# A change to a kernel

A Trainium2 kernel in raw Bass. Each change is traced through the code before it is run; then its result is given, and at the end why.

## The inputs

From the reference program:

~~~python
kernel_name = 'mk_conv_seq_d2_conv_nhwc256_r2_77eefb'
~~~

The reference program's inputs, by name, type and shape:

~~~text
x: float32 [2, 128, 128, 128]
L0_conv_n1_g: float32 [128]
L0_conv_n1_b: float32 [128]
L0_conv_n2_g: float32 [128]
L0_conv_n2_b: float32 [128]
L0_conv_w1: float32 [2, 8, 16, 16]
L0_conv_b1: float32 [2, 8, 16]
L0_conv_w2: float32 [2, 8, 16, 16]
L0_conv_b2: float32 [2, 8, 16]
L0_conv_mw1: float32 [128, 512]
L0_conv_mb1: float32 [512]
L0_conv_mw2: float32 [512, 128]
L0_conv_mb2: float32 [128]
L1_conv_n1_g: float32 [128]
L1_conv_n1_b: float32 [128]
L1_conv_n2_g: float32 [128]
L1_conv_n2_b: float32 [128]
L1_conv_w1: float32 [2, 8, 16, 16]
L1_conv_b1: float32 [2, 8, 16]
L1_conv_w2: float32 [2, 8, 16, 16]
L1_conv_b2: float32 [2, 8, 16]
L1_conv_mw1: float32 [128, 512]
L1_conv_mb1: float32 [512]
L1_conv_mw2: float32 [512, 128]
L1_conv_mb2: float32 [128]
~~~

## The kernel

This version passes the check below. Parts that the changes do not touch are left out, as marked.

~~~python
from contextlib import ExitStack
import numpy as np
import concourse.bass as bass
from concourse import mybir
F32 = mybir.dt.float32
F32R = mybir.dt.float32r
I32 = mybir.dt.int32
ALU = mybir.AluOpType
ACT = mybir.ActivationFunctionType
P = 128
IMAGES, LAYERS = 2, 2
H = W = C = 128
HALF = C // 2
BLOCK = 16
QUART = HALF // 2
BLOCKS = QUART // BLOCK
LATENT = 4 * C
CHUNKS = LATENT // P
KWS = W // 2
ROWS = 4
TILES = H // ROWS
TOK = ROWS * W
GROUP = 4
CGROUPS = C // GROUP
BATCHES = KWS // GROUP
UNITS = 2 * BATCHES + 2
LN_EPS = 1e-5
LAM = 0.01
DC = float(np.sqrt(H * W))
THIRD = float(np.sqrt(3 / 8))
MAGIC = float(0x5F3759DF - 2 ** 22 - 2 ** 30)
STEPS = [(layer, image) for layer in range(LAYERS) for image in range(IMAGES)]
LAG = 2
PAIRS = TILES // 2
RS = PAIRS + 1
Z_POOL = TILES - 2
BATCH = (2, 4, 4, 5, 5, 5, 4, 3)
PRO_POOL = (0, 2, 2, 2, 2, 3, 1, 1)
PRO_ACT = (2, 2, 2, 3, 3, 2, 2, 1)
CHAIN = 10
MASKS = 4 * BLOCKS
EVEN = KWS + 1
FOLD_E, FOLD_O = EVEN, P - EVEN + KWS // 2
MASK_AT = 7 * P + FOLD_E + FOLD_O
CONSTS = MASK_AT + MASKS
PB = 8
R_DVE = 20
EARLY = 13
SOON = 24
V_DVE = SOON // 2 + 2
V_ACT = CGROUPS - V_DVE
R_POOL0 = TILES - R_DVE
ROW0_BATCH = 4
Z_DVE0 = TILES - sum(PRO_ACT) - sum(PRO_POOL)
SPEC_IN, VEC_IN = 16 * 13, 16 * 5
PAIRED = UNITS // 2
EDGE_PAIR = 4
RAW_IN = MLP_IN = 16 * 2
X_CREDIT = 2
HELD = TILES - 1
HELD_BANK = (6, 7, 0, 2)
def row_of():
    h = np.arange(P)
    h[:HALF], h[HALF] = np.arange(1, HALF + 1), 0
    return h
def dft_constants():
    n = np.arange(P, dtype=np.float64)
    h = row_of().astype(np.float64)
    turn = 2 * np.pi / P
    scale = 1 / np.sqrt(P)
    k = np.arange(EVEN, dtype=np.float64)
    cos = np.cos(turn * np.outer(n, k)) * scale
    sin = np.sin(turn * np.outer(n, k)) * scale
    fw = np.stack([cos[:, :KWS], -sin[:, :KWS]], 2)
    fw[:, 0, 1] = cos[:, KWS]
    ks = np.concatenate([[0, KWS], np.arange(2, KWS, 2), np.arange(1, KWS, 2)])
    fh = np.concatenate([np.cos(turn * np.outer(h, ks)), np.sin(turn * np.outer(h, ks[2:]))], 1) * scale
    k_of = np.concatenate([ks, -ks[2:]])
    fold_e, fold_o = fh[:HALF, :EVEN].copy(), fh[:HALF, P - FOLD_O:].copy()
# ... lines 80 to 82 left out
    folds = np.tile(np.concatenate([fold_e, fold_o], 1), (2, 1))
# ... lines 84 to 97 left out
    def __init__(self, eng, sem):
        self.eng, self.sem, self.base, self.trip, self.n = eng, sem, 0, None, 0
    def add(self, ins):
        ins.then_inc(self.sem, 1)
        self.n += 1
    def settle(self):
        at = self.base + self.n
        self.eng.wait_ge(self.sem, at if self.trip is None else self.trip * self.per + at)
    def enter(self, trip, per, first):
        self.base, self.n, self.trip, self.per = self.base + self.n - first * per, 0, trip, per
    def leave(self, end):
        assert self.n == self.per, self.n
        self.base, self.n, self.trip = self.base + end * self.per, 0, None
def afno(nc, x, consts, params, out):
    ctx = ExitStack()
    with ctx:
        top = [(nc.sbuf_base + 63) // 64 * 64]
        def at(name, shape, offset, dtype=F32):
            return nc.alloc_sbuf_tensor_at(name, shape, dtype, offset=offset)
        def size(shape):
            return int(np.prod(shape[1:])) * 4
        def sb(name, shape, dtype=F32):
            offset = top[0]
            top[0] = (offset + size(shape) + 31) // 32 * 32
            return at(name, shape, offset, dtype)
        def sem(name):
            return ctx.enter_context(nc.semaphore(name))
# ... lines 125 to 137 left out
        def rows_of(s):
            return paired[s % 2]
        def spec_of(s):
            return spectra[(s + 1) % 2]
        def folded_of(s):
            return folded[(s + 1) % 2]
        def y_of(s):
            return columns_of[s % 2]
        def v_of(s):
            return paired[(s + 1) % 2]
        def resid_of(s):
            return arena[s % 2]
        cst = sb("cst", [P, CONSTS])
        FW, FH, IH, DE, DO, IDENT, REVERSE = (cst[:, i * P:(i + 1) * P] for i in range(7))
        FOLDS = tuple(cst[:, 7 * P + a:7 * P + b] for a, b in ((0, FOLD_E), (FOLD_E, FOLD_E + FOLD_O)))
# ... lines 153 to 177 left out
        osb = at("osb", [P, 2, GROUP, P], o); o += size(osb.shape)
# ... lines 179 to 204 left out
        ps = ctx.enter_context(nc.psum_tensor("ps", [P, 8, 512], F32))
        between = nc.dram_tensor("between", [IMAGES, H, W, C], F32).ap()
        aside = nc.dram_tensor("aside", [IMAGES, TILES, W, ROWS, C], F32).ap()
# ... lines 208 to 212 left out
        st_pro, z_dve, z_act, z_pool, gz_done, r_done, r_dve = (
            sem(n) for n in ("st_pro", "z_dve", "z_act", "z_pool", "gz_done", "r_done", "r_dve"))
        s1_mm, a_act, a_dve = (sem(n) for n in ("s1_mm", "a_act", "a_dve"))
        s2_mm, m1_mm, m2_mm = sem("s2_mm"), sem("m1_mm"), sem("m2_mm")
        g_out, o_out, v_out, y_done = (sem(n) for n in ("g_out", "o_out", "v_out", "y_done"))
# ... lines 218 to 223 left out
        f1_mm, gelu_out, f2_mm, x_out, mb2_done, z_new = (
            sem("f1_mm"), sem("gelu_out"), sem("f2_mm"), sem("x_out"), sem("mb2_done"), sem("z_new"))
# ... lines 226 to 234 left out
        def tile_of(j, r):
            t = 2 * j + r // 2
            return t * -1 + (TILES - 1) if r % 2 else t
        def rows(dram, h0, n):
            return dram[bass.ds(h0, n), :, :].rearrange("h w c -> w h c")
        def transfers(sp, dram, tile, j, r, done, row0, store):
            last = isinstance(j, int) and 4 * j + r == TILES - 1
            h0 = tile_of(j, r) * ROWS + (1 if r % 2 == 0 or last else 0)
            whole = [(rows(dram, h0, ROWS - last), tile[:, 1:] if last else tile, done)]
            if last:
                whole.append((rows(dram, 0, 1), tile[:, 0:1], row0))
            for far, near, signal in whole:
                sp.dma_start(far if store else near, near if store else far).then_inc(signal, 16)
# ... lines 248 to 267 left out
        def spectrum_of(n):
            return n if isinstance(n, int) and n < 2 else n - 2
        def place(c):
            return c % HALF, c // HALF
        def evict_a(copy, s, q, g, cg, r):
            dst = spec_of(s)[:, :, q, g ^ q, :, bass.ds(GROUP * cg, GROUP)]
            return copy(dst, ps[:, 2 + r].rearrange("p (i k r) -> p k r i", i=GROUP, r=2))
        def pairs(row):
            return row.rearrange("p (t e) -> p t e", e=2)
        def zrow(s, h):
            return rows_of(s)[:, :, bass.ds(h, 1), :].rearrange("p t h e -> p t (h e)")
        RESID_IN = (16 * 4, 16 * 4, 16 * (TILES - 8))
        def by_row(tile):
            return tile.rearrange("p h (t e) -> p h t e", e=2)
        def ztile(s, h0):
            return rows_of(s)[:, :, bass.ds(h0, ROWS), :].rearrange("p t h e -> p h t e")
        def zplace(j, r):
            return (2 * j + r // 2 + TILES // 2) * ROWS if r % 2 else tile_of(j, r) * ROWS
        def gains(g):
            return pairs(g).unsqueeze(1).to_broadcast([P, ROWS, C // 2, 2])
        def evict_v(copy, s, cg, r):
            n = GROUP // 2
            return copy(v_of(s)[:, bass.ds(n * cg, n), :, :], ps[:, r].rearrange("p (t e h) -> p t h e", t=n, e=2))
        def load_weights(eng, p):
            for g in range(2):
                for r in range(2):
                    own_rows = slice(HALF * g + QUART * r, HALF * g + QUART * (r + 1))
                    turn = slice(None, None, -1 if r else 1)
                    for w, q0, q1, h in ((1, 0, 2, g), (0, 0, 1, g), (0, 1, 2, 1 - g)):
                        given_rows = slice(QUART * h, QUART * (h + 1))
                        eng.dma_start(wraw[own_rows, w, :, q0:q1], p["blocks"][given_rows, w, turn, q0:q1]).then_inc(
                            spec_in, 16)
            b2 = p["b2"].unsqueeze(0).to_broadcast([P, 2, 2, HALF])
            eng.dma_start(b2rep[:, :, :, :], b2).then_inc(spec_in, 16)
        @block.sync
        def _(sp):
            def load_vectors(layer):
                p = params[layer]
                halves = p["vectors"].rearrange("(r g i) v q -> g r i v q", r=2, g=2)
                for g in range(2):
                    own_rows = slice(HALF * g, HALF * (g + 1))
                    sp.dma_start(vectors[own_rows, 0:3, :], halves[g]).then_inc(vec_in, 16)
                    sp.dma_start(swapped[own_rows, :, :], halves[1 - g]).then_inc(vec_in, 16)
                sp.dma_start(betarow[0:1, :], p["n1_b"]).then_inc(vec_in, 16)
            def load_gain(layer):
                sp.dma_start(gain1[:, :], params[layer]["n1_g"].to_broadcast([P, C])).then_inc(gain_in, 16)
            def load_raw(layer):
                sp.dma_start(mw1raw[:, :], params[layer]["mw1"]).then_inc(raw_in, 16)
                sp.dma_start(columns[:, :], params[layer]["columns"]).then_inc(raw_in, 16)
            def load_mlp(layer):
                p = params[layer]
                sp.dma_start(mw2[:, layer], p["mw2"].rearrange("(m k) c -> k m c", m=CHUNKS)).then_inc(mlp_in, 16)
                sp.dma_start(mb2rep[:, :], p["mb2"].to_broadcast([P, C])).then_inc(mlp_in, 16)
            def load_first(b, a, n, h):
                sp.dma_start(first[:, a:a + n, :], rows(source[0], h, n)).then_inc(x_in[b], 16)
# ... lines 323 to 334 left out
            def slot_of(t):
                return 2 * t if t < TILES // 2 else 2 * (TILES - 1 - t) + 1
            turns = sorted(range(TILES), key=lambda t: t if t < R_DVE else 2 * (t - R_DVE) + 1)
            for t in turns:
                if t < R_DVE:
                    sp.wait_ge(r_dve, t + 1)
                else:
                    sp.wait_ge(r_done, t - R_DVE + 1)
                sp.dma_start(aside[0, slot_of(t)], first[:, ROWS * t:ROWS * t + ROWS, :]).then_inc(
                    early_st if t < EARLY else late_st, 16)
            def put_aside(s, j, r):
                sp.wait_ge(r_done, R_POOL0 + TILES * s + 4 * j + r + 1)
                to = aside[(s + 1) % 2, bass.ds(4 * j + r, 1)].rearrange("t w h c -> w (t h) c")
                sp.dma_start(to, gz[:, r]).then_inc(gz_st[r], 16)
            for s, (layer, _) in enumerate(STEPS):
# ... lines 350 to 359 left out
                if s % IMAGES == 0:
                    load_raw(layer)
                sp.wait_ge(y_done, (UNITS + 1) * (s + 1))
                if s % IMAGES == 0:
                    load_mlp(layer)
# ... lines 365 to 368 left out
                def load(j, r):
                    sp.wait_ge(r_done, R_POOL0 + TILES * s + 4 * j + r - 3)
                    transfers(sp, source[s + 1], xnext[:, r], j, r, xn_in[r], row0_in, False)
                def load_last():
                    for r in (2, 3):
                        transfers(sp, source[s + 1], xlast[:, r - 2], TILES // 4 - 1, r, last_in, row0_in, False)
                def store(j, r):
                    sp.wait_ge(x_out, X_CREDIT + TILES * s + 4 * j + r + 1)
                    transfers(sp, target[s], xout[:, r % 2], j, r, x_st[r % 2], row0_st, True)
# ... lines 378 to 413 left out
        def _(pe):
# ... lines 415 to 427 left out
            def evicted(s, cg):
                if s == 0:
                    pe.wait_ge(a_act, cg + 1)
                else:
                    pe.wait_ge(a_dve, CGROUPS * (s - 1) + cg + 1)
# ... lines 433 to 466 left out
            def dft_h(s, n, units=(0,)):
                if s:
                    g = spectrum_of(n + units[-1])
                    if g >= 2:
                        pe.wait_ge(g_out, 2 * BATCHES * s + g - 1)
                    for i in range(GROUP):
                        for o in range(2):
                            for u in units:
                                q = (n + u) % 2
                                for x in range(2):
                                    own_rows = slice(HALF * x, HALF * x + HALF)
                                    cols = slice(HALF * (x ^ q), HALF * (x ^ q) + HALF)
                                    dst = slice(P * i, P * i + EVEN) if o == 0 else slice(P * (i + 1) - FOLD_O, P * (i + 1))
                                    mm = pe.matmul(ps[cols, q, dst],
                                                   folded_of(s)[own_rows, GROUP * (g // 2) + i, o, q].rearrange(
                                                       "p r c -> p (r c)"),
                                                   FOLDS[o][own_rows], start=(i == 0 and o == 0), stop=True,
                                                   skip_group_check=True)
                    mm.then_inc(s2_mm, len(units))
                    return
                for u in units:
                    whole_dft_h(s, n + u)
            def whole_dft_h(s, n):
                g, q = spectrum_of(n), n % 2
                b = g // 2
                if g >= 2:
                    pe.wait_ge(g_out, 2 * BATCHES * s + g - 1)
                for i in range(GROUP):
                    mm = pe.matmul(ps[:, q, P * i:P * i + P],
                                   spec_of(s)[:, GROUP * b + i, q].rearrange("p g r c -> p (g r c)"), FH,
                                   start=True, stop=True)
                mm.then_inc(s2_mm, 1)
            def mix1(s, p):
                alone = p == 1
                if not alone:
                    pe.wait_ge(g_out, 2 * BATCHES * s + spectrum_of(2 * p + 1) + 1)
                if p:
                    pe.wait_ge(o_out, UNITS * s + 2 * p)
                def quarters(j0, j1, depth, src, dst, kind, start=False):
                    for q in range(2):
                        for g in range(2):
                            own_rows = slice(HALF * g + depth[0], HALF * g + depth[1])
                            cols = slice(HALF * (g ^ q), HALF * (g ^ q) + HALF)
                            to = ps[cols, 2 + q].rearrange("p (j k) -> p j k", j=GROUP)[:, j0:j1]
                            mm = pe.matmul(to[:, :, dst[0]:dst[1]], w1s[own_rows, kind, q].rearrange("p r c -> p (r c)"),
                                           gsb[own_rows, q, j0:j1, src[0]:src[1]], start=start, stop=True,
                                           skip_group_check=True)
                    return mm
                def sums(j0, j1, depth, even, plus, minus, start=False):
                    quarters(j0, j1, depth, (0, EVEN), (0, EVEN), even, start)
                    quarters(j0, j1, depth, (2, EVEN), (EVEN, P), even)
                    quarters(j0, j1, depth, (EVEN, P), (2, EVEN), plus)
                    return quarters(j0, j1, depth, (EVEN, P), (EVEN, P), minus)
                if alone:
                    mm = sums(0, 1, (QUART, HALF), 1, 3, 0, True)
                elif p:
                    mm = sums(0, GROUP, (0, HALF), 0, 1, 2, True)
                else:
                    sums(1, GROUP, (0, HALF), 0, 1, 2, True)
                    sums(0, 1, (0, QUART), 0, 1, 2)
                    for q in range(2):
                        mm = pe.matmul(ps[:, 2 + q, 0:1], IDENT, dcbias[:, q:q + 1], start=False, stop=True,
                                       skip_group_check=True)
                mm.then_inc(m1_mm, 2)
            def mix2(s, p):
                kws = 1 if p == 1 else GROUP
                if s == 0 and p == 1:
                    pe.wait_ge(r_dve, R_DVE)
                if p >= 2:
                    pe.wait_ge(v_out, UNITS * s + 2 * p - 2)
                for q in range(2):
                    pe.wait_ge(o_out, UNITS * s + 2 * p + q + 1)
                    for i in range(kws):
                        at_ = GROUP * HALF * q + HALF * i
                        for c in range(2):
                            for g in range(2):
                                own_rows, k = slice(HALF * g, HALF * (g + 1)), slice(HALF * c, HALF * (c + 1))
                                mm = pe.matmul(ps[k, 4 + 2 * (p % 2) + g, at_:at_ + HALF], osb[own_rows, q, i, k],
                                               w2s[own_rows, q].rearrange("p r c -> p (r c)"), start=True, stop=True)
                mm.then_inc(m2_mm, 2)
            def filter_(s):
                for cg in (CGROUPS // 2 - 2, CGROUPS // 2 - 1):
                    evicted(s, cg)
                pe.wait_ge(x_out, X_CREDIT + TILES * s - (s > 0))
                dft_h(s, 0)
                for cg in (CGROUPS - 2, CGROUPS - 1):
                    evicted(s, cg)
                dft_h(s, 1)
                pe.wait_ge(spec_done, 1 + s // IMAGES)
                mix1(s, 0)
                dft_h(s, 4, (0, 1))
                for p in range(PAIRED):
                    if p + 1 < PAIRED:
                        mix1(s, p + 1)
                    if p == EDGE_PAIR + 1:
                        pe.wait_ge(y_done, (UNITS + 1) * s + 2 * EDGE_PAIR + 2)
                    mix2(s, p)
                    if p == EDGE_PAIR:
                        edges(s)
                    if p + 3 < PAIRED:
                        dft_h(s, 2 * p + 6, (0, 1))
                if s:
                    fc1_held(s, 0)
                    fc1_held(s, 1)
                else:
                    pe.wait_ge(v_out, UNITS * s + UNITS - 2)
                    keep_warm(8, 6)
            def edges(s):
                pe.wait_ge(t_edge, s + 1)
                pe.wait_ge(v_out, UNITS * s + 2 * EDGE_PAIR)
                for i, m in enumerate((REVERSE, IDENT)):
                    mm = pe.matmul(ps[:, 6, 0:2 * C], m, tedge[:, i].rearrange("p k c -> p (k c)"),
                                   start=(i == 0), stop=(i == 1))
                mm.then_inc(x_mm, 1)
            def turned(s, cg):
                if cg > SOON + 3:
                    pe.wait_ge(v_act, V_ACT * s + cg // 2 + 1 + (cg - SOON - 3) // 2)
                elif cg % 2:
                    pe.wait_ge(v_dve, V_DVE * s + cg // 2 + 1)
                else:
                    pe.wait_ge(v_act, V_ACT * s + cg // 2 + 1)
            def first_pair(s, a, b):
                if a == 0:
                    pe.wait_ge(h2_done, TILES * s)
                    if s:
                        pe.wait_ge(gelu_out, CHUNKS * (TILES * s - 1) + 2)
                for cg in (b - 2, b - 1):
                    turned(s, cg)
                t = slice(GROUP // 2 * a, GROUP // 2 * b)
                for bank, m, h0 in ((6, DE, 0), (7, DO, HALF)):
                    dst = ps[:, bank - (2 if a else 0), 0:ROWS * GROUP * (b - a)]
                    mm = pe.matmul(dst, m, v_of(s)[:, t, h0:h0 + ROWS, :], start=True, stop=True)
                mm.then_inc(iw_soon if a == 0 else iw_mm, 1)
            def idft_h(s):
                pe.wait_ge(y_done, (UNITS + 1) * (s + 1) - 1)
                for cg in range(CGROUPS):
                    if cg == CGROUPS // 2:
                        pe.wait_ge(y_done, (UNITS + 1) * (s + 1))
                    if cg >= 4:
                        turned(s, cg - 4)
                    for i in range(GROUP):
                        ch, q = place(GROUP * cg + i)
                        mm = pe.matmul(ps[:, cg % 4, P * i:P * i + P],
                                       y_of(s)[:, q, ch, :], IH, start=True, stop=True)
                    mm.then_inc(ih_mm, 1)
                    if cg == SOON + 1:
                        first_pair(s, 0, SOON)
            def mlp_bias(s):
                pe.wait_ge(raw_in, RAW_IN * (s // IMAGES + 1))
                for m in range(CHUNKS):
                    mm = pe.matmul(ps[:, 3, m:m + 1], mw1raw[:, P * m:P * m + P], beta2[:, 0:1],
                                   start=(m == 0), stop=(m == CHUNKS - 1), skip_group_check=True)
                mm.then_inc(mlp_b_mm, 1)
            def idft_w(s, p):
                pe.wait_ge(h2_done, TILES * s + 2 * p)
                even = v_of(s)[:, :, bass.ds(p * ROWS, ROWS), :]
                odd = v_of(s)[:, :, bass.ds(p * ROWS + HALF, ROWS), :]
                pe.matmul(ps[:, 6], DE, even, start=True, stop=True)
                if isinstance(p, int) and p == PAIRS - 1:
                    dst = ps[:, 7].rearrange("p (t h e) -> p t h e", h=ROWS, e=2)
                    pe.matmul(dst[:, :, :3], DO, odd[:, :, :3], start=True, stop=True, skip_group_check=True)
                    mm = pe.matmul(dst[:, :, 3], DE, odd[:, :, 3], start=False, stop=True, skip_group_check=True)
                else:
                    mm = pe.matmul(ps[:, 7], DO, odd, start=True, stop=True)
                mm.then_inc(iw_mm, 1)
            def turn(s, n, r):
                pe.wait_ge(hn_done, TILES * s + n + 1)
                if not (isinstance(n, int) and n < 2):
                    pe.wait_ge(lo_out, TILES * s + n - 1)
                for i in range(ROWS):
                    mm = pe.transpose(ps[:, 4 + r % 2, P * i:P * i + P], hn[:, r % 2, i, :], IDENT)
                mm.then_inc(t_mm, 1)
            def products(layer, r, m, bank):
                h, l = mw1h[:, layer, P * m:P * m + P], mw1l[:, layer, P * m:P * m + P]
                pe.matmul(bank, h, hth[:, r % 2, :], start=True, stop=False)
                pe.matmul(bank, h, htl[:, r % 2, :], start=False, stop=False)
                pe.matmul(bank, l, hth[:, r % 2, :], start=False, stop=True).then_inc(f1_mm, 1)
            def fc1_held(s, m):
                if m == 0:
                    pe.wait_ge(lo_out, TILES * s)
                    pe.wait_ge(v_out, UNITS * s + UNITS - 2)
                products((s - 1) // IMAGES, HELD, m, ps[:, HELD_BANK[m]])
            def fc2_held(s):
                for m in range(CHUNKS):
                    pe.wait_ge(gelu_out, CHUNKS * (TILES * s - 1) + m + 1)
                    for i in range(ROWS):
                        mm = pe.matmul(ps[:, HELD % 2, P * i:P * i + P], gel[:, HELD % 2, m, P * i:P * i + P],
                                       mw2[:, (s - 1) // IMAGES, m, :], start=(m == 0 and i == 0), stop=(m == CHUNKS - 1),
                                       skip_group_check=True)
                mm.then_inc(f2_mm, 1)
            def fc1(s, n, r, m):
                if m == 0:
                    pe.wait_ge(lo_out, TILES * s + n + 1)
                if not (isinstance(n, int) and n == 0 and m < 2):
                    pe.wait_ge(gelu_out, CHUNKS * TILES * s + CHUNKS * n + m - 1)
                products(s // IMAGES, r, m, ps[:, 2 + m % 2])
            def fc2(s, n, r, m):
                pe.wait_ge(gelu_out, CHUNKS * TILES * s + CHUNKS * n + m + 1)
                if m == 0:
                    pe.wait_ge(x_out, X_CREDIT + TILES * s + n - 1)
                for i in range(ROWS):
                    mm = pe.matmul(ps[:, r % 2, P * i:P * i + P], gel[:, r % 2, m, P * i:P * i + P], mw2[:, s // IMAGES, m, :],
                                   start=(m == 0 and i == 0), stop=(m == CHUNKS - 1), skip_group_check=True)
                if m == CHUNKS - 1:
                    mm.then_inc(f2_mm, 1)
            def keep_warm(n, bank=2):
                for _ in range(n):
                    pe.matmul(ps[:, bank, 0:P], IDENT, FH, start=True, stop=True)
# ... lines 675 to 699 left out
                def tile(j, r):
                    n = 4 * j + r
                    known = n if isinstance(j, int) else 4
                    for m in range(CHUNKS):
                        if known + 1 < end:
                            fc1(s, n + 1, r + 1, m)
                        fc2(s, n, r, m)
                        if m == 0 and r % 2 == 0 and known + 4 < TILES:
                            idft_w(s, 2 * j + r // 2 + 2)
                        if m == 1 and known + 2 < TILES:
                            turn(s, n + 2, r + 2)
# ... lines 711 to 724 left out
        def _(act):
            def a_out(s, q, g, j, r):
                act.wait_ge(s1_mm, CGROUPS * s + CGROUPS // 2 * q + CGROUPS // 4 * g + 4 * j + r + 1)
                evict_a(act.copy, s, q, g, 4 * j + r, r).then_inc(a_act, 1)
            def upper_copy(s, q, j, r):
                act.wait_ge(s1_mm, CGROUPS * s + CGROUPS // 2 * q + 4 * j + 2 * r + 1)
                act.copy(hn[:, r].rearrange("p a b -> p (a b)"), ps[:, 2 + 2 * r]).then_inc(a_act, 1)
            def g_copy(s, n, q, first=False):
                act.wait_ge(s2_mm, 2 * BATCHES * s + spectrum_of(n) + 1)
                if not first:
                    act.wait_ge(m1_mm, UNITS * s + n - 1)
                act.copy(gsb[:, q].rearrange("p j k -> p (j k)"), ps[:, q]).then_inc(g_out, 1)
            def o_relu(s, n, q, kws=GROUP):
                act.wait_ge(m1_mm, UNITS * s + n + 1)
                if not (isinstance(n, int) and n < 2):
                    act.wait_ge(m2_mm, UNITS * s + n - 1)
                dst = osb[:, q, 0:kws, :].rearrange("p j k -> p (j k)")
                act.activation(dst, ps[:, 2 + q, 0:P * kws], ACT.Relu, bias=b1v[:, q:q + 1]).then_inc(o_out, 1)
            def v_out_(s, cg, r):
                act.wait_ge(ih_mm, CGROUPS * s + cg + 1)
                evict_v(act.copy, s, cg, r).then_inc(v_act, 1)
# ... lines 746 to 758 left out
            def hi(s, n, r):
                act.wait_ge(t_mm, TILES * s + n + 1)
                act.copy(hth[:, r % 2, :], ps[:, 4 + r % 2]).then_inc(hi_out, 1)
            def gelu(s, n, r, m):
                act.wait_ge(f1_mm, CHUNKS * TILES * s + CHUNKS * n + m + 1)
                if m == 0 and not (isinstance(n, int) and n < 2):
                    act.wait_ge(f2_mm, TILES * s + n - 1)
                act.activation(gel[:, r % 2, m, :], ps[:, 2 + m % 2], ACT.Gelu, bias=mb1f[:, s // IMAGES, m:m + 1]).then_inc(
                    gelu_out, 1)
            def gelu_held(s, m):
                act.wait_ge(f1_mm, CHUNKS * (TILES * s - 1) + m + 1)
                if m == 0:
                    act.wait_ge(f2_mm, TILES * s - 2)
                act.activation(gel[:, HELD % 2, m, :], ps[:, HELD_BANK[m]], ACT.Gelu,
                               bias=mb1f[:, (s - 1) // IMAGES, m:m + 1]).then_inc(gelu_out, 1)
            act.dma_start(cst[:, CONSTS - MASKS:], consts[:, CONSTS - MASKS:]).then_inc(mask_in, 16)
            load_weights(act, params[0])
# ... lines 776 to 783 left out
            for s in range(len(STEPS)):
# ... lines 785 to 809 left out
                for q in range(2):
                    o_relu(s, 2 + q, q, kws=1)
                def batch(b, last=False):
                    n = 2 * b + 2
                    if not last:
                        for q in range(2):
                            g_copy(s, n + 2 + q, q)
                    for q in range(2):
                        o_relu(s, n + q, q)
# ... lines 819 to 821 left out
                if s:
                    gelu_held(s, 0)
                    gelu_held(s, 1)
                act.wait_ge(y_done, (UNITS + 1) * (s + 1))
                with act.Fori(0, SOON // 4) as j:
                    for r in (0, 2):
# ... lines 828 to 844 left out
                def tile(j, r):
                    n = 4 * j + r
                    known = n if isinstance(j, int) else 4
                    for m in range(CHUNKS):
                        if m == 2 and known + 2 < TILES:
                            hi(s, n + 2, (r + 2) % 4)
                        if known + 1 < end:
                            gelu(s, n + 1, (r + 1) % 4, m)
                        if m == 0 and known + 2 < TILES:
                            normal(s, j + (r + 2) // 4, (r + 2) % 4, 1)
                        if m == 3 and known + 3 < TILES:
                            normal(s, j + (r + 3) // 4, (r + 3) % 4, 0)
# ... lines 857 to 865 left out
        def _(dve):
            own = Chain(dve, dve_own)
            def scale_spectral(n):
                dve.wait_ge(dc_mm, 2 * (n + 1))
                own.add(dve.tensor_scalar(dcbias[:, :], ps[:, 7, 0:2], DC, None, ALU.mult))
                own.add(dve.tensor_scalar(betarow[0:1, :], betarow[0:1, :], DC, None, ALU.mult))
                for q in range(2):
                    for kind in range(4):
                        t = w1s[:, kind, q].rearrange("p r c -> p (r c)")
                        own.add(dve.tensor_scalar(t, t, gain64[q], None, ALU.mult))
                own.settle()
                dve.nop().then_inc(spec_done, 1)
            def bn(buf, row, to):
                for i in range(ROWS - 2, -1, -2):
                    src = buf[:, bass.ds(row + i, 2), :].rearrange("p h c -> p c h")
                    ins = dve.bn_stats(to[:, i:i + 2, :].rearrange("p h k -> p (h k)"), src)
                return ins
            dve.nop().then_inc(x_out, X_CREDIT)
            def chain_step(b, k):
# ... lines 885 to 899 left out
                elif k == 5:
                    own.add(dve.scalar_tensor_tensor(y, t, 1.875, y, ALU.add, ALU.mult))
                elif k == 6:
                    own.add(dve.tensor_tensor(t, y, y, ALU.mult))
                elif k == 8:
                    own.add(dve.scalar_tensor_tensor(y, t, 1.5, y, ALU.add, ALU.mult))
                else:
                    own.add(dve.tensor_tensor(t, t, v, ALU.mult))
            for b in range(len(BATCH)):
# ... lines 909 to 912 left out
                for i in range(2 * BATCH[b]):
                    h = ROWS * t0 + 2 * i
                    src = first[:, h:h + 2, :].rearrange("p h c -> p c h")
                    ins = dve.bn_stats(pst[:, h:h + 2, :].rearrange("p h k -> p (h k)"), src)
                    if i == 2 * BATCH[b] - 1:
                        own.add(ins)
# ... lines 919 to 934 left out
            def fold_out(s, q, j, r):
                dve.wait_ge(a_act, CGROUPS + CGROUPS // 2 * (s - 1) + CGROUPS // 4 * q + 2 * j + r + 1)
                dve.wait_ge(s1_mm, CGROUPS * s + CGROUPS // 2 * q + 4 * j + 2 * r + 2)
                upper = hn[:, r].rearrange("p a b -> p (a b)").rearrange("p (i k r) -> p k r i", i=GROUP, r=2)
                lower_ = ps[:, 3 + 2 * r].rearrange("p (i k r) -> p k r i", i=GROUP, r=2)
                for o, op in enumerate((ALU.add, ALU.subtract)):
                    dst = folded_of(s)[:, :, o, q, :, bass.ds(GROUP * (2 * j + r), GROUP)]
                    dve.tensor_tensor(dst, upper, lower_, op).then_inc(a_dve, 1)
            def residual(t):
                if t == 0:
                    dve.wait_ge(gain_in, 16)
                    own.add(dve.tensor_copy(ps[:, 7, C:2 * C], gain1[:, :]))
                    dve.wait_ge(z_dve, Z_DVE0)
                    dve.wait_ge(z_act, sum(PRO_ACT))
                    dve.wait_ge(z_pool, sum(PRO_POOL))
                    own.settle()
                else:
                    dve.wait_ge(r_dve, t)
                h = slice(ROWS * t, ROWS * t + ROWS)
                tmp = ps[:, 6].rearrange("p (h c) -> p h c", h=ROWS)
                own.add(dve.tensor_tensor(by_row(tmp), ztile(0, ROWS * t), gains(ps[:, 7, C:2 * C]), ALU.mult))
                own.settle()
                dve.tensor_tensor(first[:, h, :], first[:, h, :], tmp, ALU.add).then_inc(r_dve, 1)
            def shrink(s, n, b, q, odd, kws=GROUP):
                dve.wait_ge(m2_mm, UNITS * s + n + 1)
                v, cl = vsb[:, q, :, 0:kws], csb[:, q, :, 0:kws]
                bias = b2cols[:, q].rearrange("p (g i) r -> p g i r", g=2).unsqueeze(3).to_broadcast([P, 2, QUART, kws, 2])
                at_ = GROUP * HALF * q
                src = ps[:, 4 + 2 * odd:6 + 2 * odd, at_:at_ + HALF * kws].rearrange(
                    "p g (j r i) -> p g i j r", j=kws, r=2)
                dve.tensor_tensor(v.rearrange("p (g i) j r -> p g i j r", g=2), src, bias, ALU.add).then_inc(v_out, 1)
                dve.wait_ge(v_out, UNITS * s + n + 1)
                own.add(dve.tensor_scalar(cl, v, -LAM, LAM, ALU.max, ALU.min))
                own.settle()
                if kws == 1 or isinstance(b, int) and b == 0:
                    edge = yedge[:, 0 if kws > 1 else 1, :, :, q].rearrange("p r c -> p c r")
                    ins = dve.tensor_tensor(edge, v[:, :, 0], cl[:, :, 0], ALU.subtract)
                    if kws == 1:
                        ins.then_inc(y_done, 1)
                        return
                    own.add(ins)
                    dst, v, cl = y_of(s)[:, q, :, 2:2 * GROUP], v[:, :, 1:], cl[:, :, 1:]
                else:
                    dst = y_of(s)[:, q, :, bass.ds(2 * GROUP * b, 2 * GROUP)]
                v, cl = (t.rearrange("p c j r -> p c (j r)") for t in (v, cl))
                dve.tensor_tensor(dst, v, cl, ALU.subtract).then_inc(y_done, 1)
            def edges(s):
                dve.wait_ge(y_done, (UNITS + 1) * s + 4)
                own.settle()
                shift = yedge[0:1, 0, 0].rearrange("p c q -> p q c")
                own.add(dve.tensor_tensor(shift, shift, betarow[0:1, :].rearrange("p (q c) -> p q c", q=2), ALU.add))
                own.settle()
                for i, op in enumerate((ALU.add, ALU.subtract)):
                    ins = dve.tensor_tensor(tedge[:, i], yedge[:, :, 0].rearrange("p k c q -> p k (c q)"),
                                            yedge[:, :, 1].rearrange("p k c q -> p k (c q)"), op)
                ins.then_inc(t_edge, 1)
            def edges_out(s):
                dve.wait_ge(x_mm, s + 1)
                dst = y_of(s)[:, :, :, 0:2].rearrange("p q c r -> p r q c")
                src = ps[:, 6, 0:2 * C].rearrange("p (r c q) -> p r q c", r=2, q=2)
                for r in range(2):
                    ins = dve.tensor_scalar(dst[:, r], src[:, r], 0.5, None, ALU.mult)
                ins.then_inc(y_done, 1)
            def v_out_(s, cg, r):
                dve.wait_ge(ih_mm, CGROUPS * s + cg + 1)
                evict_v(dve.tensor_copy, s, cg, r).then_inc(v_dve, 1)
            def split_weights(s):
                dve.wait_ge(raw_in, RAW_IN * (s // IMAGES + 1))
                h, l = mw1h[:, s // IMAGES, :], mw1l[:, s // IMAGES, :]
                own.add(dve.tensor_scalar(h, mw1raw[:, :], gain2[:, 0:1], None, ALU.mult))
                own.settle()
                dve.scalar_tensor_tensor(l, mw1raw[:, :], gain2[:, 0:1], h.bitcast(F32),
                                         ALU.mult, ALU.subtract).then_inc(mlp_w, 1)
            def shift_bias(s):
                dve.wait_ge(mlp_b_mm, s // IMAGES + 1)
                dve.tensor_tensor(mb1f[:, s // IMAGES, :], ps[:, 3, 0:CHUNKS], mb1[:, :], ALU.add).then_inc(mlp_b, 1)
            def first_sums(s, a, b):
                t = slice(GROUP // 2 * a, GROUP // 2 * b)
                top, low = (by_row(resid_of(s)[:, ROWS * e:ROWS * e + ROWS, :])[:, :, t] for e in range(2))
                even, odd = (ps[:, bank - (2 if a else 0), 0:ROWS * GROUP * (b - a)].rearrange(
                    "p (t h e) -> p h t e", h=ROWS, e=2) for bank in (6, 7))
                return top, low, even, odd
            def h2_evens(s, a, b):
                top, low, even, _ = first_sums(s, a, b)
                own.add(dve.tensor_tensor(top, even, top, ALU.add))
                own.add(dve.tensor_tensor(low, even[:, ::-1], low, ALU.add))
            def h2_odds(s, a, b):
                top, low, _, odd = first_sums(s, a, b)
                own.add(dve.tensor_tensor(top, odd, top, ALU.add))
                own.add(dve.tensor_tensor(low, low, odd[:, ::-1], ALU.subtract))
            def h2(s, i, h):
# ... lines 1026 to 1031 left out
                if last:
                    dve.tensor_tensor(low[:, 0:1], odd[:, 3:], low[:, 0:1], ALU.add)
                    own.add(dve.tensor_tensor(low[:, 1:], even[:, 2::-1], low[:, 1:], ALU.add))
                    own.settle()
                    dve.tensor_tensor(top[:, 0:3], odd[:, 0:3], top[:, 0:3], ALU.add)
                    ins = dve.tensor_tensor(low[:, 1:], low[:, 1:], odd[:, 2::-1], ALU.subtract)
                else:
                    own.add(dve.tensor_tensor(low, even[:, ::-1], low, ALU.add))
                    own.settle()
                    dve.tensor_tensor(top, odd, top, ALU.add)
                    ins = dve.tensor_tensor(low, low, odd[:, ::-1], ALU.subtract)
                ins.then_inc(h2_done, 2)
            def lower(s, n, r):
                dve.wait_ge(hi_out, TILES * s + n + 1)
                dve.tensor_tensor(htl[:, r % 2, :], ps[:, 4 + r % 2], hth[:, r % 2, :].bitcast(F32),
                                  ALU.subtract).then_inc(lo_out, 1)
            def x_new(s, i, r):
                n = 4 * i + r
                known = n if isinstance(i, int) else 4
                dve.wait_ge(f2_mm, TILES * s + n + 1)
                dve.wait_ge(mb2_done, TILES * s + n + 1)
                if not (s == 0 and known < 2):
                    dve.wait_ge(x_st[r % 2], 16 * (TILES // 2 * s) + (n - r % 2) * 8)
                if s and known == 1:
                    dve.wait_ge(row0_st, 16 * s)
                t = resid_of(s)[:, bass.ds(ROWS * n, ROWS), :].rearrange("p h c -> p (h c)")
                dve.tensor_tensor(xout[:, r % 2].rearrange("p h c -> p (h c)"), ps[:, r % 2], t, ALU.add).then_inc(
                    x_out, 1)
            def held_out(s):
                dve.wait_ge(f2_mm, TILES * s)
                dve.wait_ge(mlp_w, s // IMAGES + 1)
                dve.wait_ge(x_st[HELD % 2], 16 * (TILES // 2 * s - 1))
                dve.tensor_tensor(xout[:, HELD % 2].rearrange("p h c -> p (h c)"), ps[:, HELD % 2],
                                  hold[:, :, :].rearrange("p h c -> p (h c)"), ALU.add).then_inc(x_out, 1)
            def last_tile(s):
                dve.wait_ge(f2_mm, TILES * (s + 1))
                dve.wait_ge(mb2_done, TILES * (s + 1))
                dve.wait_ge(x_st[1], 16 * (TILES // 2 * (s + 1) - 1))
                t = resid_of(s)[:, ROWS * (TILES - 1):, :].rearrange("p h c -> p (h c)")
                dve.tensor_tensor(xout[:, 1].rearrange("p h c -> p (h c)"), ps[:, 1], t, ALU.add).then_inc(x_out, 1)
            for s in range(len(STEPS)):
                last = s == len(STEPS) - 1
                if s:
                    dve.wait_ge(x_out, X_CREDIT + TILES * s - 1)
                    dve.wait_ge(mb2_done, TILES * s)
                if s == 0:
                    for t in range(R_DVE):
                        residual(t)
                    dve.wait_ge(r_done, R_POOL0)
                else:
                    for q in range(2):
                        with dve.Fori(0, CGROUPS // 8) as j:
                            for r in range(2):
                                fold_out(s, q, j, r)
                        if q == 0 and s % IMAGES == 0:
                            scale_spectral(s // IMAGES)
                for q in range(2):
                    shrink(s, q, 0, q, 0)
                for q in range(2):
                    shrink(s, 2 + q, BATCHES, q, 1, kws=1)
                edges(s)
                def batch(b, odd):
                    for q in range(2):
                        shrink(s, 2 * b + 2 + q, b, q, odd)
                        if isinstance(b, int) and b + 1 == EDGE_PAIR and q == 0:
                            edges_out(s)
                for b in range(1, EDGE_PAIR):
                    batch(b, (b + 1) % 2)
                with dve.Fori(EDGE_PAIR // 2, BATCHES // 2 - 1) as i:
                    own.enter(i, 4, EDGE_PAIR // 2)
                    for h in range(2):
                        batch(2 * i + h, 1 - h)
                own.leave(BATCHES // 2 - 1)
                batch(BATCHES - 2, 1)
                batch(BATCHES - 1, 0)
                dve.wait_ge(y_done, (UNITS + 1) * (s + 1))
                with dve.Fori(0, SOON // 4) as j:
                    for r in (1, 3):
                        v_out_(s, 4 * j + r, r)
                if s % IMAGES == 0:
                    split_weights(s)
                dve.wait_ge(resid_in[0], RESID_IN[0] * (s + 1))
                v_out_(s, SOON + 1, 1)
                dve.wait_ge(iw_soon, s + 1)
                h2_evens(s, 0, SOON)
                v_out_(s, SOON + 3, 3)
                own.settle()
                h2_odds(s, 0, SOON)
                own.settle()
                def pair(i, h):
                    q = 2 * i + h
                    known = q if isinstance(i, int) else 4
                    main = known < PAIRS
# ... lines 1125 to 1204 left out
        def _(pool):
            own = Chain(pool, pool_own)
            def build_spectral(n):
                pool.wait_ge(spec_in, SPEC_IN * (n + 1))
                if n:
                    pool.wait_ge(y_done, (UNITS + 1) * IMAGES * n)
                for dst, raw, cols in ((w1s[:, 0], wraw[:, 0], ((0, 1), (1, 0))), (w1s[:, 1], wraw[:, 0], ((1, 0), (0, 2))),
                                       (w1s[:, 2], wraw[:, 0], ((1, 3), (0, 1))), (w1s[:, 3], wraw[:, 0], ((0, 2), (1, 3))),
# ... lines 1213 to 1221 left out
            def scale(s, h0, tmp, mirror=False):
                z = ztile(s, h0)[:, ::-1] if mirror else ztile(s, h0)
                pool.tensor_tensor(by_row(tmp), z, gains(gain1[:, :]), ALU.mult).then_inc(gz_done, 1)
            def residual(to, xtile, tmp):
                pool.tensor_tensor(to, xtile, tmp, ALU.add).then_inc(r_done, 1)
# ... lines 1227 to 1254 left out
                def z_rows(j, r):
                    h0 = zplace(j, r)
                    for k in range(ROWS):
                        row = (2 + r % 2) * ROWS + k
                        ins = pool.tensor_scalar(zrow(s + 1, h0 + (ROWS - 1 - k if r % 2 else k)), pairs(xnext[:, r, k, :]), rstd[:, r // 2, row:row + 1],
                                                 shift[:, r // 2, row:row + 1], ALU.mult, ALU.add)
                    ins.then_inc(z_new, 1)
                def bias(s, j, r):
                    t = resid_of(s)[:, bass.ds(ROWS * (4 * j + r), ROWS), :]
                    b = mb2rep[:, :].unsqueeze(1).to_broadcast([P, ROWS, C])
                    if 4 * j + r == HELD and not last:
                        pool.wait_ge(x_out, X_CREDIT + TILES * s)
                        pool.tensor_tensor(hold[:, :, :], t, b, ALU.add).then_inc(mb2_done, 1)
                    else:
                        pool.tensor_tensor(t, t, b, ALU.add).then_inc(mb2_done, 1)
                def ready(j, r):
                    pool.wait_ge(rs_done, RS * s + 2 * (j + 1) + r // 2 + 1)
                def scaled(j, r):
                    m = 4 * j + r
                    if m < Z_POOL:
                        pool.wait_ge(z_new, Z_POOL * s + m + 1)
                    else:
                        pool.wait_ge(z_dve, Z_DVE0 + 2 * s + m - Z_POOL + 1)
                    if s or m >= 4:
                        pool.wait_ge(gz_st[r], 16 * (TILES // 4 * s + j))
                    scale(s + 1, zplace(j, r), gz[:, r], r % 2 == 1)
                def added(j, r):
                    m = 4 * j + r
                    pool.wait_ge(gz_done, R_POOL0 + TILES * s + m + 1)
                    residual(gz[:, r], xnext[:, r] if m < Z_POOL else xlast[:, r - 2], gz[:, r])
                def biased(n):
                    pool.wait_ge(hn_done, TILES * s + n + 1)
                    bias(s, n // 4, n % 4)
# ... lines 1288 to 1310 left out
_PARAMS = ["n1_g", "n1_b", "n2_g", "n2_b", "w1", "b1", "w2", "b2", "mw1", "mb1", "mw2", "mb2"]
def kernel(**inputs):
# ... lines 1313 to 1318 left out
    def given(name, a):
        a = _np.ascontiguousarray(a)
        arrays[f"in_{name}_dram"] = a
        return nc.dram_tensor(f"in_{name}_dram", a.shape, _mybir.dt.from_np(a.dtype), kind="ExternalInput").ap()
    def laid_out(layer):
        p = {n: _np.asarray(inputs[f"L{layer}_conv_{n}"]) for n in _PARAMS}
        def twice(a):
            return _np.concatenate([a, a], 0)
        def by_row(w):
            return w.reshape(2, 2, HALF, BLOCK).transpose(2, 0, 1, 3)
# ... lines 1329 to 1343 left out
    out = nc.dram_tensor("out_0_dram", (IMAGES, H, W, C), _mybir.dt.float32, kind="ExternalOutput").ap()
# ... lines 1345 to 1348 left out
~~~

## The check

Each version is built for the chip and then run in the instruction-level simulator with its race detector on. The run must end, and the outputs must be finite and agree with the reference within bounds. A version can fail by a data race, a semaphore race, a deadlock, NaN or inf, wrong values, a read of memory that it has not written, or a refusal by the build. The simulator fills memory that was never written with NaN and refuses most reads of bytes that still belong to an earlier tile.

## Change 1, to the kernel above

~~~diff
--- before.py
+++ after.py
@@ -543,7 +543,7 @@
                                 own_rows, k = slice(HALF * g, HALF * (g + 1)), slice(HALF * c, HALF * (c + 1))
                                 mm = pe.matmul(ps[k, 4 + 2 * (p % 2) + g, at_:at_ + HALF], osb[own_rows, q, i, k],
                                                w2s[own_rows, q].rearrange("p r c -> p (r c)"), start=True, stop=True)
-                mm.then_inc(m2_mm, 2)
+                    mm.then_inc(m2_mm, 1)
             def filter_(s):
                 for cg in (CGROUPS // 2 - 2, CGROUPS // 2 - 1):
                     evicted(s, cg)
~~~

### Trace

1. The diff has one hunk, in `mix2`. `mm.then_inc(m2_mm, 2)` stood after the `for q` loop. `mm.then_inc(m2_mm, 1)` now stands inside it, after `for i`. It touches semaphore `m2_mm` and, through its waiters, PSUM banks 4 to 7, `osb` and `vsb`. No shape, operand or address changes.

2. Counts. Each `mix2(s, p)` call formerly added 2 once; now it adds 1 after q=0 and 1 after q=1. PAIRED = UNITS // 2 with BATCHES = 16, so UNITS = 34 and PAIRED = 17. For s=0: p=0 gives 1, 2; p=8 gives 17, 18; p=16 gives 33, 34. For s=1 the base is 34, which matches `UNITS * s`. Totals are unchanged, every value is reached no later than before, and PE is the only printed incrementer. No wait becomes unsatisfiable, and no second source can satisfy one.

3. Does the first increment cover all of the q=0 data? It sits on the last matmul of q=0 (i = kws-1, c = 1, g = 1). The Trainium skill's TensorE page says matmuls start and complete in program order, so all q=0 outputs have landed when the value becomes 2p+1. The values read at `n = 2p` are therefore final.

4. The first waiter is ACT's `o_relu`: `act.wait_ge(m2_mm, UNITS * s + n - 1)` before overwriting `osb[:, q]`. For n=2 (p=1, q=0) `n < 2` is false and the wait is for 1: mix2(0)'s q=0 has finished reading `osb[:, 0]`. For n=3 it is for 2: `osb[:, 1]` has been read. For n=18 the wait is for 17, the q=0 half of p=8; for n=33 it is for 32, both halves of p=15. Each wait names exactly the half it overwrites, so early release is harmless here.

5. The second waiter is DVE's `shrink`: `dve.wait_ge(m2_mm, UNITS * s + n + 1)`. For p=0, q=0 this is 1. Before the change, 1 was reached only with 2, after both halves. Now DVE goes on after q=0 alone. It reads `src = ps[:, 4 + 2 * odd:6 + 2 * odd, at_:at_ + HALF * kws]` with `at_ = GROUP * HALF * q`: banks 4 and 5, columns 0 to 255, all 128 partitions.

6. What does PE do meanwhile? With q=1 it waits only on `pe.wait_ge(o_out, UNITS * s + 2 * p + q + 1)`, i.e. 2, an ACT count. It then writes `ps[k, 4 + 2 * (p % 2) + g, at_:at_ + HALF]` with `at_` = 256: banks 4 and 5 again, columns 256 to 511, k covering partitions 0 to 63 and 64 to 127. The columns are disjoint, but the bank and quadrants are the same.

7. Does anything order that write against the DVE read? The PE wait on `v_out` occurs once per call, `if p >= 2: pe.wait_ge(v_out, UNITS * s + 2 * p - 2)`, and covers pair p-2 only. `o_out` comes from `o_relu`, which for n=1 waits on `m1_mm` alone; `mix1` raises that by 2 at once, so the q=1 relu does not depend on `shrink`. No edge runs from shrink q=0 to mix2 q=1, or the reverse. The PSUM page of the Trainium skill says a TensorE write and a VectorE read in one bank × quadrant collide even at disjoint columns, and that the hardware does not arbitrate.

8. Overlap in time: the q=0 shrink reads 2 × 64 × 4 = 512 fp32 elements per partition from PSUM, several hundred nanoseconds at the 1x rate. ACT's q=1 relu was released along with the q=0 relu, so PE's 16 matmuls of q=1 can fall inside that read. Pair p=8 repeats it in banks 4 and 5, p=15 in banks 6 and 7. For p=1, kws=1: DVE reads columns 0 to 63 of banks 6 and 7 while PE writes 256 to 319. The pattern repeats in every pair and step.

9. Is data also damaged through `start=True` of q=1? It clears written bits across the bank, not data, and each block here is a single matmul with start, so nothing accumulates. Values alone would stand; the fault is access overlap.

10. Other users of these banks: PE's `edges` waits `v_out` for 2 * EDGE_PAIR = 8, covering shrinks through p=3, and mix2(5) waits `y_done` for edges_out. Neither depends on the moved increment. mix2(p) against shrink(p-2) remains covered by the `v_out` wait: p=2 waits for 2, both shrinks of p=0.

11. Weighing: the semaphore arithmetic and the `osb` reuse hold. The lost order between shrink q=0 and mix2 q=1 in one bank pair is present from p=0 of the first step. Values, liveness and build rules give no earlier fault. The forecast is a PSUM bank conflict between PE writes and DVE reads.

Verdict before the run: it fails with a data race (chance of passing: 10 in 100).

### Result

The version failed with a data race.

~~~text
PsumBankConflict: PSUM bank conflict (core 0): DVE READ(ps) and the earlier PE WRITE(ps) both use PSUM bank 4, partitions 0-31, and nothing orders them: the earlier instruction is PE instruction #239 and engine DVE is only synchronized with PE instructions through #226.
Prior Instruction I-1532 :  PE Matmult out=[dt.float32@ps_set+2496:[[4096, 64], [1, 64]]] in=[dt.float32@w2s_54_set+64:[[128, 64], [1, 64]], dt.float32@osb_71_set+896:[[1024, 64], [1, 64]]] start_tensor_calc=True stop_tensor_calc=True tile_size=(64, 64) tile_position=(0, 0) 
Current Instruction I-13900 : DVE TensorTensor wait:S[m2_mm]>=1 out=[dt.float32@vsb_72_set:[[1024, 128], [1, 512]]] in=[dt.float32@ps_set+2048:[[4096, 128], [512, 2], [1, 32], [32, 8]], dt.float32@b2cols_59_set:[[256, 128], [2, 64], [0, 4], [1, 2]]] op=AluOpType.add  update:S[v_out]++1
~~~

## Trying a fix

Step 7 found it: `S[m2_mm]>=1` synchronizes DVE through PE #226, the last q=0 matmul; #239 is the thirteenth of q=1, in bank 4 from column 448. This repair makes `shrink` wait for both halves, leaving the early `osb` release to `o_relu`.

~~~diff
--- before.py
+++ after.py
@@ -957,5 +957,5 @@
                 dve.tensor_tensor(first[:, h, :], first[:, h, :], tmp, ALU.add).then_inc(r_dve, 1)
             def shrink(s, n, b, q, odd, kws=GROUP):
-                dve.wait_ge(m2_mm, UNITS * s + n + 1)
+                dve.wait_ge(m2_mm, UNITS * s + n + (2 - q))
                 v, cl = vsb[:, q, :, 0:kws], csb[:, q, :, 0:kws]
                 bias = b2cols[:, q].rearrange("p (g i) r -> p g i r", g=2).unsqueeze(3).to_broadcast([P, 2, QUART, kws, 2])
~~~

For q=0 the wait becomes `UNITS * s + n + 2`, for q=1 it stays `n + 1`: both name the pair's second increment, so no q=1 write is open when DVE reads. The largest target is 34 per step, which the last pair supplies, and `mix2` never waits for its own pair's `shrink`, so no cycle arises. `o_relu` still uses the single counts and overwrites only the half already read. The remaining risk is an order hidden in left-out lines. Chance of passing: 93 in 100.

The patched version passed the check.

The run confirms that making `shrink` wait for `n + (2 - q)` closes the fault in the simulator; it was not run on a chip. The patch cures it: both halves of a pair have landed before DVE reads their shared banks. It gives up the q=0 `shrink` starting after its own half, and keeps the `osb` release per half for `o_relu`. Separate banks per half, with two pairs still open at once, would take eight banks, and `dft_h` and `mix1` already use banks 0 to 3.

## Why change 1 failed

The rule comes from the PSUM page of the Trainium skill: two engines must be ordered per bank and quadrant, disjoint columns included. In the passing kernel `mm.then_inc(m2_mm, 2)` after the q loop kept DVE out until both halves had landed. By that page, when the accesses overlap a chip raises `PSUM_COLLISION` and the reader mostly gets wrong data.

The trace in hindsight. The forecast was right. Steps 5 to 7 decided it.

Step 10 has false words. It says of the `edges` and mix2(5) waits that "Neither depends on the moved increment". Both do, indirectly: `v_out` and `y_done` are raised by DVE behind `shrink`'s wait on `m2_mm`. The values 8 and 10 still cover what the step says, so its conclusion stands, and in the patched version too.

Step 4 matters for the repair: the patched version still relies on its per-half counts for `osb`. The overlap time in step 8 is an estimate; the message reports missing order, not timing.

To carry over. When a semaphore increment is moved earlier to release a consumer per half, check whether the halves share a PSUM bank and quadrant with nothing else ordering the two engines there, since disjoint columns do not separate the accesses of two engines.
